# A change to a kernel

A Trainium2 kernel in raw Bass. Each change is traced through the code before it is run; then its result is given, and at the end why.

## The reference

~~~python
import numpy as np
import jax
import jax.numpy as jnp
def _softmax(x, axis=-1):
    return jax.nn.softmax(x, axis=axis)
def _gelu(x):
    return jax.nn.gelu(x, approximate=True)
def _silu(x):
    return jax.nn.silu(x)
def _sigmoid(x):
    return jax.nn.sigmoid(x)
def _layernorm(x, axis=-1, eps=1e-05):
    m = jnp.mean(x, axis=axis, keepdims=True)
    v = jnp.var(x, axis=axis, keepdims=True)
    return (x - m) / jnp.sqrt(v + eps)
def _scatter_add(tgt, idx, src, axis=0):
    return tgt.at[idx].add(src)
def _segment_sum(src, seg, n):
    return jax.ops.segment_sum(src, seg, n)
kernel_name = 'mk_gnn_ffn_d1_gnn_r64_52285f'
def setup_inputs(seed: int=0):
    np.random.seed(seed)
    _w = jnp.asarray
    def _rec_inputs():
        import jax
        import jax.numpy as jnp
        _gk = jax.random.key(seed)
        x = -0.000125 + 0.9999 * jax.random.normal(jax.random.fold_in(_gk, 1), (1024, 512), jnp.float32)
        src = jax.random.randint(jax.random.fold_in(_gk, 2), (16384,), 0, 1024, jnp.int32)
        dst = jax.random.randint(jax.random.fold_in(_gk, 3), (16384,), 0, 1024, jnp.int32)
        _o = jnp.argsort(dst, stable=True)
        src = src[_o]
        dst = dst[_o]
        edge_weight = jax.random.uniform(jax.random.fold_in(_gk, 12), (16384,), jnp.float32, 0.0, 0.999998)
        return (x, src, dst, edge_weight)
    x, src, dst, edge_weight = _rec_inputs()
    def _L0_gnn_setup():
        import jax, jax.numpy as jnp
        import numpy as np
        N_NODES = 1024
        key = jax.random.key(seed)
        k1, k2, k3, k4, k5 = jax.random.split(key, 5)
        in_dim, out_dim, n_edges = (512, 512, 8192)
        H = jax.random.normal(k1, (N_NODES, in_dim), dtype=jnp.float32)
        stdv = 1.0 / np.sqrt(out_dim)
        W = jax.random.uniform(k2, (in_dim, out_dim), minval=-stdv, maxval=stdv, dtype=jnp.float32)
        bias = jnp.zeros((out_dim,), dtype=jnp.float32)
        edge_row = jax.random.randint(k3, (n_edges,), 0, N_NODES, dtype=jnp.int32)
        edge_col = jax.random.randint(k4, (n_edges,), 0, N_NODES, dtype=jnp.int32)
        edge_val = jax.random.uniform(k5, (n_edges,), dtype=jnp.float32)
        return {'H': H, 'W': W, 'bias': bias, 'edge_row': edge_row, 'edge_col': edge_col, 'edge_val': edge_val}
    _L0_gnn_all = _L0_gnn_setup()
    _L0_gnn_in = {k: v for k, v in _L0_gnn_all.items() if k in ('W', 'bias')}
    del _L0_gnn_all
    def _L0_ffn_setup():
        import jax, jax.numpy as jnp
        import numpy as np
        B, S, D = (1, 64, 512)
        E, K, H = (64, 2, 256)
        HS = 32
        EPS = 1e-05
        key = jax.random.key(seed)
        ks = jax.random.split(key, 16)
        n = lambda k, shp, s=0.02: jax.random.normal(k, shp, dtype=jnp.float32) * s
        return {'x': jax.random.normal(ks[0], (B, S, D), dtype=jnp.float32), 'Wg': n(ks[1], (E, D)), 'bg': n(ks[2], (E,)), 'gamma': 1.0 + n(ks[3], (E, D)), 'beta': n(ks[4], (E, D)), 'W1': n(ks[5], (E, D, H)), 'b1': n(ks[6], (E, H)), 'W3': n(ks[7], (E, D, H)), 'b3': n(ks[8], (E, H)), 'W2': n(ks[9], (E, H, D)), 'b2': n(ks[10], (E, D)), 'gs': 1.0 + n(ks[11], (D,)), 'bs': n(ks[11], (D,)), 'Ws1': n(ks[12], (D, HS)), 'bs1': n(ks[12], (HS,)), 'Ws3': n(ks[13], (D, HS)), 'bs3': n(ks[13], (HS,)), 'Ws2': n(ks[14], (HS, D)), 'bs2': n(ks[15], (D,))}
    _L0_ffn_all = _L0_ffn_setup()
    _L0_ffn_in = {k: v for k, v in _L0_ffn_all.items() if k in ('Wg', 'bg', 'gamma', 'beta', 'W1', 'b1', 'W3', 'b3', 'W2', 'b2', 'gs', 'bs', 'Ws1', 'bs1', 'Ws3', 'bs3', 'Ws2', 'bs2')}
    del _L0_ffn_all
    return {'x': x, 'src': src, 'dst': dst, 'edge_weight': edge_weight, 'L0_gnn_W': _L0_gnn_in['W'], 'L0_gnn_bias': _L0_gnn_in['bias'], 'L0_ffn_Wg': _L0_ffn_in['Wg'], 'L0_ffn_bg': _L0_ffn_in['bg'], 'L0_ffn_gamma': _L0_ffn_in['gamma'], 'L0_ffn_beta': _L0_ffn_in['beta'], 'L0_ffn_W1': _L0_ffn_in['W1'], 'L0_ffn_b1': _L0_ffn_in['b1'], 'L0_ffn_W3': _L0_ffn_in['W3'], 'L0_ffn_b3': _L0_ffn_in['b3'], 'L0_ffn_W2': _L0_ffn_in['W2'], 'L0_ffn_b2': _L0_ffn_in['b2'], 'L0_ffn_gs': _L0_ffn_in['gs'], 'L0_ffn_bs': _L0_ffn_in['bs'], 'L0_ffn_Ws1': _L0_ffn_in['Ws1'], 'L0_ffn_bs1': _L0_ffn_in['bs1'], 'L0_ffn_Ws3': _L0_ffn_in['Ws3'], 'L0_ffn_bs3': _L0_ffn_in['bs3'], 'L0_ffn_Ws2': _L0_ffn_in['Ws2'], 'L0_ffn_bs2': _L0_ffn_in['bs2']}
def reference(x, src, dst, edge_weight, L0_gnn_W, L0_gnn_bias, L0_ffn_Wg, L0_ffn_bg, L0_ffn_gamma, L0_ffn_beta, L0_ffn_W1, L0_ffn_b1, L0_ffn_W3, L0_ffn_b3, L0_ffn_W2, L0_ffn_b2, L0_ffn_gs, L0_ffn_bs, L0_ffn_Ws1, L0_ffn_bs1, L0_ffn_Ws3, L0_ffn_bs3, L0_ffn_Ws2, L0_ffn_bs2):
    import jax
    import jax.numpy as jnp
    def _L0_gnn_ref(H, W, bias, edge_row, edge_col, edge_val):
        import jax, jax.numpy as jnp
        import numpy as np
        N_NODES = 1024
        HW = H @ W
        msgs = edge_val[:, None] * HW[edge_col]
        out = jax.ops.segment_sum(msgs, edge_row, num_segments=N_NODES)
        out = out + bias
        return jax.nn.relu(out)
    def _L0_ffn_ref(x, Wg, bg, gamma, beta, W1, b1, W3, b3, W2, b2, gs, bs, Ws1, bs1, Ws3, bs3, Ws2, bs2):
        import jax, jax.numpy as jnp
        import numpy as np
        B, S, D = (1, 64, 512)
        E, K, H = (64, 2, 256)
        HS = 32
        EPS = 1e-05
        shape = x.shape
        xt = x.reshape(-1, D)
        T = xt.shape[0]
        scores = jax.nn.sigmoid(xt @ Wg.T + bg)
        w, idx = jax.lax.top_k(scores, K)
        w = w / w.sum(-1, keepdims=True)
        cw = jnp.zeros((T, E), xt.dtype).at[jnp.arange(T)[:, None], idx].add(w)
        mu = xt.mean(-1, keepdims=True)
        var = ((xt - mu) ** 2).mean(-1, keepdims=True)
        nx = (xt - mu) * jax.lax.rsqrt(var + EPS)
        W1p = gamma[:, :, None] * W1
        b1p = b1 + jnp.einsum('ed,edh->eh', beta, W1)
        W3p = gamma[:, :, None] * W3
        b3p = b3 + jnp.einsum('ed,edh->eh', beta, W3)
        h1 = jnp.einsum('td,edh->eth', nx, W1p) + b1p[:, None, :]
        h3 = jnp.einsum('td,edh->eth', nx, W3p) + b3p[:, None, :]
        h = jax.nn.silu(h1) * h3
        hw = h * cw.T[:, :, None]
        y = jnp.einsum('eth,ehd->td', hw, W2) + cw @ b2
        nxs = nx * gs + bs
        hs = jax.nn.silu(nxs @ Ws1 + bs1) * (nxs @ Ws3 + bs3)
        z = hs @ Ws2 + bs2
        return (y + z).reshape(shape)
    x = x + _L0_gnn_ref(_layernorm(x, axis=-1), L0_gnn_W, L0_gnn_bias, src, dst, edge_weight)
    x = x + _L0_ffn_ref(_layernorm(x, axis=-1)[None], L0_ffn_Wg, L0_ffn_bg, L0_ffn_gamma, L0_ffn_beta, L0_ffn_W1, L0_ffn_b1, L0_ffn_W3, L0_ffn_b3, L0_ffn_W2, L0_ffn_b2, L0_ffn_gs, L0_ffn_bs, L0_ffn_Ws1, L0_ffn_bs1, L0_ffn_Ws3, L0_ffn_bs3, L0_ffn_Ws2, L0_ffn_bs2)[0]
    return x
_drawn_inputs = setup_inputs
def setup_inputs(seed=0):
    import zlib
    import numpy as np
    out = dict(_drawn_inputs(seed))
    spreads = {'L0_gnn_bias': (0.0, 0.1)}
    factors = {'L0_ffn_Wg': 2.8,
     'L0_ffn_bg': 8.0,
     'L0_ffn_gamma': 8.0,
     'L0_ffn_beta': 8.0,
     'L0_ffn_W1': 3.243,
     'L0_ffn_b1': 8.0,
     'L0_ffn_W3': 3.181,
     'L0_ffn_b3': 8.0,
     'L0_ffn_W2': 3.184,
     'L0_ffn_b2': 5.57,
     'L0_ffn_gs': 8.0,
     'L0_ffn_bs': 8.0,
     'L0_ffn_Ws1': 6.345,
     'L0_ffn_bs1': 8.0,
     'L0_ffn_Ws3': 6.176,
     'L0_ffn_bs3': 8.0,
     'L0_ffn_Ws2': 6.207,
     'L0_ffn_bs2': 3.941}
    for name, (base, spread) in spreads.items():
        noise = np.random.default_rng([zlib.crc32(name.encode()), seed]).standard_normal(out[name].shape)
        drawn = base * np.exp(spread * noise) if base else spread * noise
        out[name] = jnp.asarray(drawn.astype(out[name].dtype))
    for name, factor in factors.items():
        out[name] = (out[name] * factor).astype(out[name].dtype)
    return out
~~~

## The kernel

This version passes the check below. Parts that the changes do not touch are left out, as marked.

~~~python
import numpy as np
import concourse.bass as bass
from concourse import mybir
from contextlib import ExitStack
N, D = 1024, 512
EDGES = 16384
EXPERTS, HID, HS = 64, 256, 32
EPS = 1e-5
P = 128
NB = N // P
DC = D // P
HC = HID // P
# ... lines 13 to 15 left out
CAP = 80
ROUNDS = -(-N // CAP)
LIST = ROUNDS * CAP
REC = 4
RING = 8
GROUPS = EXPERTS // RING
XG, AHEAD = 8, 6
YS = 4
NOWHERE = 60000.0
def moe_gnn(nc, x, src, dst, ew, W, bias, Wg, bg, gamma, beta, W1, b1, W3, b3, W2, b2,
# ... lines 26 to 29 left out
    AX = mybir.AxisListType.X
    ds = bass.ds
    ctx = ExitStack()
    with ctx:
        def sb(name, shape, dt=f32):
            return ctx.enter_context(nc.sbuf_tensor(name, shape, dt))
        def sem(name):
            return ctx.enter_context(nc.semaphore(name))
# ... lines 38 to 42 left out
        X = sb("X", [P, NB, D])
        A = sb("A", [P, (N + WIN) * 8])
        HW = sb("HW", [P, NB, D])
        GW = sb("GW", [P, DC, D])
        osl = sb("osl", [P, 2, 8, P])
        M = sb("M", [P, 2, QUAD, P])
        xh = sb("xh", [P, 2, D])
        xhT = sb("xhT", [P, 2, DC, P])
        AT = sb("AT", [P, 2, NB, P])
        eT = sb("eT", [P, 3, P])
        wrow = sb("wrow", [1, 2 * P])
        wbase = wrow[:, P:2 * P].bitcast(i32)
        rounds_sb = sb("rounds_sb", [1, 2], i32)
        ident = sb("ident", [P, P])
        ones = sb("ones", [P, P])
# ... lines 58 to 64 stand in the diff
        gT = sb("gT", [P, DC, EXPERTS])
        bT = sb("bT", [P, DC, EXPERTS])
# ... lines 67 to 73 stand in the diff
        raw_b13 = AT[0:64, 1, 4:8, :]
        edge_src, edge_dst = xhT[:, 0, 0, :].bitcast(i32), xhT[:, 0, 1, :].bitcast(i32)
        edge_w = xhT[:, 0, 2, :]
        d8 = xhT[:, 0, 3, :].bitcast(i32)
# ... lines 78 to 80 left out
        slof = xhT[:, 1, 3, :]
        Ws = HW[:, NB - 1, 0:4 * 64].rearrange("p (c n) -> p c n", c=DC)
        Wsb = HW[:, NB - 1, 4 * 64:8 * 64].rearrange("p (c n) -> p c n", c=DC)
        sentinel = HW[:, 0:5, :].rearrange("p b d -> p (b d)")[:, 0:EXPERTS * LIST * REC // P]
# ... lines 85 to 91 stand in the diff
        vr = route_buf[:, 1536:1664]
        er = route_buf[:, 1664:1760]
        sg = route_buf[:, 1760:1856]
        oh = [GW[:, 0, 128 * i:128 * i + 128].rearrange("p (k e) -> p k e", k=2) for i in range(2)]
        Mk = [GW[:, 1, 64 * i:64 * i + 64] for i in range(2)]
        C = GW[:, 1, 128:192]
        tb = GW[:, 1, 192:256]
        junk = GW[:, 1, 256:320]
# ... lines 100 to 108 stand in the diff
        ysb = [late[0:CAP, o + 512 * i:o + 512 * i + 512] for i in range(YS)]
        o += 512 * YS
        xe = [late[:, o + 320 * i:o + 320 * i + 320].rearrange("p (c t) -> p c t", c=DC) for i in range(2)]
        o += 640
        sl = [late[:, o + 160 * i:o + 160 * i + 160].rearrange("p (m t) -> p m t", m=HC) for i in range(2)]
        o += 320
        hT = [late[:, o + 160 * i:o + 160 * i + 160].rearrange("p (m t) -> p m t", m=HC) for i in range(2)]
        o += 320
        L = late[0:EXPERTS, o:o + CAP * REC]
        o += CAP * REC
        TOK = late[0:CAP, o:o + 64].bitcast(i32)
        DROW = late[0:CAP, o + 64:o + 128].bitcast(i32)
        CW = late[0:CAP, o + 128:o + 192]
        idx_g = late[0:CAP, o + 192:o + 192 + RING + AHEAD].bitcast(i32)
        idx_s = late[0:CAP, o + 208:o + 208 + RING].bitcast(i32)
# ... lines 124 to 132 stand in the diff
        pos = small[:, 114:116]
        key8 = [small[:, 120 + 32 * i:128 + 32 * i] for i in range(2)]
        w8 = [small[:, 128 + 32 * i:136 + 32 * i] for i in range(2)]
        rec = small[:, 192:192 + NB * 2 * REC].rearrange("p (s k a) -> p s k a", k=2, a=REC)
        mn, mx, nwin = small[:, 136:137], small[:, 137:138], small[:, 138:139]
        spanf, spani = small[:, 139:140], small[:, 140:141].bitcast(i32)
        st6 = small[:, 142:148]
        rowz = GW[0:1, 0, 384:448]
# ... lines 141 to 147 stand in the diff
        x_in = [sem(f"x_in{i}") for i in range(4)]
        late_in = sem("late_in")
        consts = sem("consts")
        sentinel_out = sem("sentinel_out")
# ... lines 152 to 159 left out
        raw_evac = sem("raw_evac")
# ... lines 161 to 169 left out
        key_copied, osl_chain, m_pool = sem("key_copied"), sem("osl_chain"), sem("m_pool")
        osl_ready = sem("osl_ready")
        m_ready = sem("m_ready")
        quad_done = [sem("first_quad_done"), sem("second_quad_done")]
# ... lines 174 to 195 stand in the diff
        list_in, list_ps, list_ready = sem("list_in"), sem("list_ps"), sem("list_ready")
        list_tok = sem("list_tok")
        idx_copied = sem("idx_copied")
        xg_in = [sem(f"xg_in{i}") for i in range(XG)]
        xe_ps, xe_ready, h_ps, sl_ready, hT_ready, y_ps, y_ready = (sem(s) for s in (
            "xe_ps", "xe_ready", "h_ps", "sl_ready", "hT_ready", "y_ps", "y_ready"))
        y_out = [sem(f"y_out{i}") for i in range(YS)]
        fin_in = [sem(f"fin_in{i}") for i in range(NB)]
# ... lines 204 to 208 left out
        W1v = W1.rearrange("e (p c) h -> e p (c h)", c=DC)
        W3v = W3.rearrange("e (p c) h -> e p (c h)", c=DC)
# ... lines 211 to 213 left out
        def _(sp):
# ... lines 215 to 222 left out
            sp.dma_start(gs4[:, 0, :], gs.rearrange("(p c) -> p c", c=DC)).then_inc(small_in, 16)
            sp.dma_start(gs4[:, 1, :], bs.rearrange("(p c) -> p c", c=DC)).then_inc(small_in, 16)
            sp.dma_start(bc[:, 0:64], bg.partition_broadcast(P)).then_inc(small_in, 16)
            sp.dma_start(bc[:, 64:96], bs1.partition_broadcast(P)).then_inc(small_in, 16)
            sp.dma_start(bc[:, 96:128], bs3.partition_broadcast(P)).then_inc(small_in, 16)
            sp.dma_start(Ws[:, :, 0:32], Ws1.rearrange("(p c) n -> p c n", c=DC)).then_inc(ws_in, 16)
            sp.dma_start(Ws[:, :, 32:64], Ws3.rearrange("(p c) n -> p c n", c=DC)).then_inc(ws_in, 16)
            xv = x.rearrange("(b p) d -> p b d", p=P)
            for i in range(4):
                sp.dma_start(X[:, 2 * i:2 * i + 2, :], xv[:, 2 * i:2 * i + 2, :]).then_inc(x_in[i], 16)
            sp.dma_start(GW[:, :, :], W.rearrange("(p c) n -> p c n", c=DC)).then_inc(gw_in, 16)
# ... lines 234 to 242 left out
            sp.dma_start(biasB, bias.partition_broadcast(P)).then_inc(late_in, 16)
            sp.dma_start(stackB[0:64, :], b2).then_inc(late_in, 16)
            sp.dma_start(stackB[64:96, :], Ws2).then_inc(late_in, 16)
            sp.dma_start(stackB[96:97, :], bs2.unsqueeze(0)).then_inc(late_in, 16)
# ... lines 247 to 256 stand in the diff
                with sp.Fori(0, GROUPS - 1) as g:
                    for u in range(RING):
                        used = sp.snap(r * EXPERTS + g * RING + (u + 1))
                        e = sp.snap(g * RING + (RING + u))
                        sp.wait_ge(y_ps, used)
                        w = W1.rearrange("e (p c) h -> e p (c h)", c=DC)
                        load_expert(e, u)
                with sp.If(r + 1 < R2):
                    for u in range(RING):
                        used = sp.snap(r * EXPERTS + (EXPERTS - RING + u + 1))
# ... lines 267 to 274 left out
            for s in range(NB):
                sp.wait_ge(fin_ready, s + 1)
                sp.dma_start(out[s * P:(s + 1) * P, :], X[:, s, :]).then_inc(out_done, 16)
            sp.wait_ge(out_done, 16 * NB)
        @block.gpsimd
        def _(pool):
            g = nc.gpsimd
            g.memset(ones[:, :], 1.0).then_inc(consts, 1)
# ... lines 283 to 289 left out
            g.memset(mhalf[:, :], -0.5).then_inc(consts, 1)
# ... lines 291 to 333 left out
            def link(ins):
                pool_n[0] += 1
                ins.then_inc(pool_chain, 1)
                pool.wait_ge(pool_chain, pool_n[0])
            def scatter_records(s):
                pool.wait_ge(rec_ready, s + 1)
# ... lines 340 to 344 left out
            pool.wait_ge(edges_ready, 3)
            link(g.affine_select(out=before, in_=ones[:, :], pattern=[[1, P]], compare_op=ALU.is_gt,
                                 fill=0.0, base=0, channel_multiplier=-1))
# ... lines 348 to 369 stand in the diff
            pool.wait_ge(tokens_ready, 1)
            R2 = pool.value_load(rounds_sb[0:1, 1:2], min_val=1, max_val=ROUNDS)
            def gather(col, b):
# ... lines 373 to 379 left out
            with pool.Fori(0, R2) as r:
# ... lines 381 to 387 left out
                def group(gi, first, last):
# ... lines 389 to 394 left out
                    if not first:
                        for b in range(YS):
                            pool.wait_ge(y_out[b], (r * (EXPERTS // YS) + gi * (RING // YS)) * 16)
# ... lines 398 to 401 left out
                    for u in range(RING):
                        if not (last and u >= RING - AHEAD):
                            if not first or u + AHEAD >= XG:
                                pool.wait_ge(xe_ps, base + (u + AHEAD - XG + 1))
# ... lines 406 to 414 left out
                for b in range(YS):
                    pool.wait_ge(y_out[b], (r + 1) * (16 * EXPERTS // YS))
        @block.scalar
        def _(act):
# ... lines 419 to 421 left out
            a.copy(R[:, :, 0:64], bank[2][:, 0:256].rearrange("p (c e) -> p c e", c=DC)).then_inc(raw_evac, 1)
            a.copy(gT[:, :, :].rearrange("p c e -> p (c e)"), bank[2][:, 256:512]).then_inc(raw_evac, 1)
            act.wait_ge(raw_transposed, 2)
            a.copy(bT[:, :, :].rearrange("p c e -> p (c e)"), bank[3][:, 0:256]).then_inc(raw_evac, 1)
            a.copy(b13T[:, :, :, :].rearrange("p a m e -> p (a m e)"), bank[3][:, 256:512]).then_inc(raw_evac, 1)
            act.wait_ge(stats_ready, 1)
            a.activation(stdv, mv[:, :, 1], ACT.Sqrt, bias=eps_c[:, :]).then_inc(std_ready, 1)
# ... lines 429 to 432 left out
            def one_hots(half, j, h, first):
# ... lines 434 to 439 left out
                a.activation(osl[:, h % 2, :, :], osl[:, h % 2, :, :], ACT.Relu, scale=-1.0, bias=1.0).then_inc(osl_ready, 1)
            def x_transposed(g, u):
                act.wait_ge(xhT_ps, g + 1)
                a.copy(xhT[:, u, :, :].rearrange("p c n -> p (c n)"), bank[4 + u][:, :]).then_inc(xhT_ready, 1)
            def x_times_w(g, u):
                act.wait_ge(hw_ps, g + 1)
                a.copy(HW[:, ds(g, 1), :].rearrange("p a n -> p (a n)"), bank[6 + u][:, :]).then_inc(hw_ready, 1)
# ... lines 447 to 460 left out
            x_times_w(NB - 1, 1)
            with act.If(R1 > 1):
                with act.Fori(1, R1) as r:
# ... lines 464 to 495 stand in the diff
                def group(g, first):
                    base = r * EXPERTS + g * RING
                    def silu(u):
                        act.wait_ge(h_ps, base + u + 1)
                        for m in range(HC):
                            ins = a.activation(sl[u % 2][:, m, :], bank[2 + u % 2][:, m * CAP:(m + 1) * CAP], ACT.Silu,
                                               bias=b13T[:, 0, m, ds(g * RING + u, 1)])
                        ins.then_inc(sl_ready, 1)
                    def result(u):
                        act.wait_ge(y_ps, base + u + 1)
                        if not first or u >= YS:
                            act.wait_ge(y_out[u % YS], (r * (EXPERTS // YS) + g * (RING // YS) + u // YS) * 16)
                        a.activation(ysb[u % YS], bank[6 + u % 2][0:CAP, :], ACT.Copy,
                                     scale=CW[:, ds(g * RING + u, 1)]).then_inc(y_ready, 1)
# ... lines 510 to 519 left out
        def _(dve):
            v = nc.vector
            chain = [0]
            def link(ins):
                chain[0] += 1
                ins.then_inc(dve_chain, 1)
                dve.wait_ge(dve_chain, chain[0])
            def mark(ins):
                chain[0] += 1
                ins.then_inc(dve_chain, 1)
                return chain[0]
            def need(*marks):
                dve.wait_ge(dve_chain, max(marks))
# ... lines 533 to 549 left out
            v.tensor_scalar(nwin, spani, 1.0, None, ALU.add).then_inc(edge_prepped, 1)
# ... lines 551 to 567 left out
            def sum_pair(r, j, with_x):
                if with_x:
                    for u in range(2):
                        b = j * 2 + u
                        v.tensor_scalar(xh[:, u, :], X[:, ds(b, 1), :].rearrange("p a n -> p (a n)"),
                                        mv[:, ds(b, 1), 0], rstd[:, ds(b, 1)],
                                        ALU.subtract, ALU.mult).then_inc(xh_ready, 1)
                done = dve.snap((r * (NB // 2) + j) * 4)
                added = dve.snap(done * (2 * QUAD))
                def bases(q):
                    _, at = nc.values_load_multi_w_load_instructions(
                        wbase[0:1, ds(j * 32 + QUAD * q, QUAD)], engines=[mybir.EngineType.DVE],
                        min_val=0, max_val=8 * N, skip_runtime_bounds_check_because="DVE bounded them by min and the keys are >= 0")
                    return at
                def sums(q, at):
                    dve.wait_ge(quad_done[q % 2], done + (q // 2 + 1))
                    for k in range(QUAD):
                        to = A[:, ds(at[k], P)]
                        dve.wait_ge(a_chain, added + (QUAD * q + k + 1))
                        v.tensor_tensor(to, to, bank[2 + q % 2][:, k * P:(k + 1) * P], ALU.add).then_inc(a_chain, 1)
                for q in range(8):
                    t, k = j * 32 + (QUAD * q + QUAD - 1), QUAD - 1
                    v.tensor_scalar(M[:, q % 2, k, :], iota[:, :], eT[:, 0, ds(t, 1)], eT[:, 2, ds(t, 1)],
                                    ALU.is_equal, ALU.mult).then_inc(m_ready, 1)
# ... lines 592 to 598 left out
            with dve.If(more > 1):
                with dve.Fori(1, R1) as r:
                    w = dve.snap(r * 3)
                    v.tensor_scalar(eT[:, 0, :], eT[:, 0, :], float(P), None, ALU.subtract).then_inc(win_chain, 1)
                    v.tensor_scalar(wrow[:, 0:P], wrow[:, 0:P], float(P), None, ALU.add).then_inc(win_chain, 1)
                    dve.wait_ge(win_chain, w - 1)
                    v.tensor_scalar(wbase, wrow[:, 0:P], float(8 * N), None, ALU.min).then_inc(win_chain, 1)
                    dve.wait_ge(win_chain, w)
                    hold(dve)
                    with dve.Fori(0, NB // 2) as j:
                        sum_pair(r, j, False)
# ... lines 610 to 625 stand in the diff
                    dve.wait_ge(late_in, 64)
                link(v.tensor_tensor(tmp, bank[4 + s % 2][:, :], biasB, ALU.add))
                v.scalar_tensor_tensor(X[:, s, :], tmp, 0.0, X[:, s, :], ALU.max, ALU.add).then_inc(x1_ready, 1)
                dve.wait_ge(x1_ready, s + 1)
                link(v.bn_stats(st6, X[:, s, :]))
                v.bn_aggr(mv1[:, s, :], st6).then_inc(mv1_ready, 1)
            def route(t):
# ... lines 633 to 645 stand in the diff
                c_m8 = mark(v.max(m8, sg[:, 0:64]))
                c_hs = mark(v.tensor_tensor(hsig, vr[:, 64:96], sg[:, 64:96], ALU.mult))
                need(c_m8)
                c_i8 = mark(v.max_index(i8, m8, sg[:, 0:64]))
                c_ss = mark(v.tensor_tensor(ssum, m8[:, 0:1], m8[:, 1:2], ALU.add))
                need(c_hs, c_i8)
                c_id = mark(v.tensor_copy(idf[i], i8[:, 0:2]))
                mark(v.tensor_tensor(stack[i][:, 64:96], hsig, vr[:, 96:128], ALU.mult))
                need(c_ss, c_id)
                c_rs = mark(v.reciprocal(rsum, ssum))
                c_oh = mark(v.tensor_tensor(oh[i], iota[:, 0:64].unsqueeze(1).broadcast_to([P, 2, 64]),
                                            idf[i].unsqueeze(2).broadcast_to([P, 2, 64]), ALU.is_equal))
                need(c_rs)
                c_cw = mark(v.tensor_scalar(cw, m8[:, 0:2], rsum, None, ALU.mult))
                need(c_oh)
                mark(v.tensor_tensor(Mk[i], oh[i][:, 0, :], oh[i][:, 1, :], ALU.add))
                need(c_cw)
                link(v.tensor_scalar(weighted, oh[i][:, 0, :], rec[:, t, 0, 2:3], None, ALU.mult))
                v.scalar_tensor_tensor(stack[i][:, 0:64], oh[i][:, 1, :], rec[:, t, 1, 2:3], weighted,
                                       ALU.mult, ALU.add).then_inc(stack_ready, 1)
            def rank(t):
                i = t % 2
                dve.wait_ge(rank_ps, t + 1)
                v.tensor_copy(stackT[i], bank[7][0:97, 0:P]).then_inc(stackT_ready, 1)
                for k in range(2):
                    c_pos = mark(v.tensor_tensor_reduce(out=junk if k else tb, in0=oh[i][:, k, :], in1=bank[7][:, 128:192],
                                                        scale=1.0, scalar=0.0, op0=ALU.mult, op1=ALU.add,
                                                        accum_out=pos[:, k:k + 1]))
                mark(v.tensor_tensor(C, C, Mk[i], ALU.add))
                need(c_pos)
# ... lines 676 to 706 stand in the diff
                dve.wait_ge(list_ps, r + 1)
                v.tensor_copy(TOK, bank[6][0:CAP, 0:64])
                v.tensor_copy(DROW, bank[6][0:CAP, 64:128])
                v.tensor_copy(CW, bank[6][0:CAP, 128:192]).then_inc(list_ready, 1)
                def rows(gi, u, count):
                    dve.wait_ge(xe_ps, count)
                    b = u % 2
                    for c in range(DC):
                        e = gi * RING + u
                        ins = v.tensor_scalar(xe[b][:, c, :], bank[b][:, c * CAP:(c + 1) * CAP], gT[:, c, ds(e, 1)],
# ... lines 717 to 719 left out
                def group(gi, last):
                    base = r * EXPERTS + gi * RING
                    for u in range(RING):
# ... lines 723 to 725 left out
                        for m in range(HC):
                            ins = v.scalar_tensor_tensor(hT[u % 2][:, m, :], bank[4 + u % 2][:, m * CAP:(m + 1) * CAP],
# ... lines 728 to 733 left out
                for i in range(YS):
                    dve.wait_ge(y_out[i], (r + 1) * (16 * EXPERTS // YS))
            for s in range(NB):
                dve.wait_ge(fin_in[s], 16)
                link(v.tensor_tensor(X[:, s, :], X[:, s, :], yfin[:, s, 0, :], ALU.add))
                v.tensor_tensor(X[:, s, :], X[:, s, :], yfin[:, s, 1, :], ALU.add).then_inc(fin_ready, 1)
        @block.tensor
        def _(pe):
# ... lines 742 to 751 left out
            for i, raw in enumerate((raw_wg, raw_g, raw_b)):
                flat = raw.rearrange("e c d -> e (c d)")
                for c in range(DC):
                    ins = t.transpose(bank[2 + i // 2][:, (i % 2) * 256 + 64 * c:(i % 2) * 256 + 64 * c + 64],
                                      flat[:, c:c + DC * (P - 1) + 1:DC], id64)
                if i == 1:
                    ins.then_inc(raw_transposed, 1)
# ... lines 759 to 771 stand in the diff
            pe.wait_ge(gw_in, 16)
            def pair(r, j, with_x):
                half = pe.snap((r * (NB // 2) + j) * 4)
                quad = pe.snap(half * 2)
                for u in range(2):
                    if with_x:
                        pe.wait_ge(xh_ready, j * 2 + u + 1)
                        for c in range(DC):
                            ins = t.transpose(bank[4 + u][:, c * P:(c + 1) * P], xh[:, u, c:c + DC * (P - 1) + 1:DC], ident[:, :])
# ... lines 781 to 804 left out
            def transpose_a(s):
                for k in range(NB):
                    ins = t.transpose(bank[2 * (s % 2) + k // 4][:, (k % 4) * P:(k % 4 + 1) * P], A3[:, k * P:(k + 1) * P, s], ident[:, :])
                    if k % 4 == 3:
# ... lines 809 to 816 stand in the diff
                    ins = t.matmul(bank[4 + s % 2][:, :], AT[:, s % 2, k, :], HW[:, k, :], start=(k == 0), stop=(k == NB - 1))
                if ks[-1] == NB - 1:
# ... lines 819 to 826 stand in the diff
            def route(b):
                pe.wait_ge(nxT_ready, b + 1)
                if b >= 1:
                    pe.wait_ge(rec_ready, b)
                for c in range(DC):
                    ins = t.matmul(bank[7][:, 0:P], nxT[b % 2][:, c, :], R[:, c, :], start=(c == 0), stop=(c == DC - 1))
                ins.then_inc(route_ps, 1)
            def rank(b):
                pe.wait_ge(stack_ready, b + 1)
                t.transpose(bank[7][0:97, 0:P], stack[b % 2], ident[:, :])
# ... lines 837 to 866 stand in the diff
            with pe.Fori(0, R2) as r:
                pe.wait_ge(list_in, (r + 1) * 16)
                hold(pe)
                for a in range(3):
                    ins = t.transpose(bank[6][0:CAP, 64 * a:64 * a + 64], L[:, a:a + REC * (CAP - 1) + 1:REC], ident[0:64, 0:64])
                ins.then_inc(list_ps, 1)
                def rows(u, count):
                    pe.wait_ge(xg_in[u % XG], count * 16)
                    for c in range(DC):
# ... lines 876 to 907 left out
                pe.wait_ge(y_ready, (r + 1) * EXPERTS)
# ... lines 909 to 926 left out
~~~

## The check

Each version is built for the chip and then run in the instruction-level simulator with its race detector on. The run must end, and the outputs must be finite and agree with the reference within bounds. A version can fail by a data race, a semaphore race, a deadlock, NaN or inf, wrong values, a read of memory that it has not written, or a refusal by the build. The simulator fills memory that was never written with NaN and refuses most reads of bytes that still belong to an earlier tile. The race detector takes semaphore waits and drains, with what follows from them, as order. Queue order serves between TensorE's matmuls and transposes, except in the row-tile case below; on another engine it does not order a compute instruction's write after an earlier compute instruction's read, whatever the distance. It also counts as data races, when nothing orders them, two engines on one PSUM bank and 32-partition quadrant, reads included; two matmuls from different row tiles of one tiling mode into one bank and quadrant; and two Pool instructions in which different Q7 cores both read or both write the same 16 partitions, the cores being counted from each operand's start partition. A wait on an engine's compute instruction covers its earlier compute instructions. Most reads of SBUF or PSUM bytes last written under another tensor's name are refused, padding included.

## Change 1, to the kernel above

~~~diff
--- before.py
+++ after.py
@@ -58,7 +58,7 @@
         iota = sb("iota", [P, P])
         tokcol = sb("tokcol", [P, 1])
         eps_c = sb("eps_c", [P, 1])
-        mhalf = sb("mhalf", [P, 1])
+        mhalf = sb("mhalf", [P, 2])
         stats = sb("stats", [P, 6 * NB])
         mv = sb("mv", [P, NB, 2])
         rstd = sb("rstd", [P, NB])
@@ -67,7 +67,6 @@
         b13T = sb("b13T", [P, 2, HC, EXPERTS])
         R = sb("R", [P, DC, P])
         bc = sb("bc", [P, P])
-        rowWg = sb("rowWg", [P, EXPERTS])
         gs4 = sb("gs4", [P, 2, DC])
         small = sb("small", [P, 256])
         raw_wg, raw_g, raw_b = AT[0:64, 0, 0:4, :], AT[0:64, 0, 4:8, :], AT[0:64, 1, 0:4, :]
@@ -85,7 +84,6 @@
         biasB = M[:, 0, :, :].rearrange("p a b -> p (a b)")
         stackB = M[0:97, 1, :, :].rearrange("p a b -> p (a b)")
         route_buf = osl[:, :, :, :].rearrange("p a b c -> p (a b c)")
-        xt = route_buf[:, 0:512]
         nx = [route_buf[:, 512:1024], xh[:, 0, :]]
         tmp = route_buf[:, 1024:1536]
         nxT = [xhT[:, i, :, :] for i in range(2)]
@@ -100,9 +98,9 @@
         hsig = GW[:, 1, 320:352]
         slot = GW[:, 1, 352:352 + 2 * NB].bitcast(i32).rearrange("p (s k) -> p s k", k=2)
         weighted = GW[:, 1, 384:448]
-        stack = [GW[:, 2, 128 * i:128 * i + 97] for i in range(2)]
+        stack = [route_buf[:, 128 * i:128 * i + 97] for i in range(2)]
         before = GW[:, 0, 256:384]
-        stackT = [GW[0:97, 3, 128 * i:128 * i + 128] for i in range(2)]
+        stackT = [GW[0:97, 2 + i // 4, 128 * (i % 4):128 * (i % 4) + 128] for i in range(NB)]
         late = A[:, :]
         xg = [late[0:CAP, 512 * i:512 * i + 512] for i in range(XG)]
         o = 512 * XG
@@ -124,9 +122,9 @@
         yfin = w13[:, 0:4, :, :, :].rearrange("p r a c h -> p (r a c h)").rearrange(
             "p (s k d) -> p s k d", s=NB, k=2)
         mv1 = small[:, 0:16].rearrange("p (s a) -> p s a", a=2)
-        mv2 = small[:, 16:32].rearrange("p (s a) -> p s a", a=2)
-        ve1, r1, nm1 = small[:, 32:40], small[:, 40:48], small[:, 48:56]
-        ve2, r2, nm2, s2 = small[:, 56:64], small[:, 64:72], small[:, 72:80], small[:, 80:88]
+        ve = small[:, 16:32].rearrange("p (s a) -> p s a", a=2)
+        rs = small[:, 32:48].rearrange("p (s a) -> p s a", a=2)
+        nm, ratio = small[:, 48:56], small[:, 56:64]
         m8, i8 = small[:, 88:96], small[:, 96:104].bitcast(u32)
         idf = [small[:, 104 + 2 * i:106 + 2 * i] for i in range(2)]
         ssum, rsum = small[:, 108:109], small[:, 109:110]
@@ -141,7 +139,7 @@
         caps = rowz[0:1, 0:ROUNDS]
         over = rowz[0:1, 16:16 + ROUNDS]
         most, nround = rowz[0:1, 32:33], rowz[0:1, 33:34]
-        stdv = ve2
+        stdv = small[:, 64:72]
         bank = [ctx.enter_context(nc.psum_tensor(f"bank{i}", [P, 512], f32)) for i in range(8)]
         edges_in, gw_in, raw_in, small_in, ws_in = (sem(s) for s in (
             "edges_in", "gw_in", "raw_in", "small_in", "ws_in"))
@@ -174,22 +172,19 @@
         a_chain = sem("a_chain")
         win_chain = sem("win_chain")
         at_ps = sem("at_ps")
-        at_act = sem("at_act")
-        at_dve = sem("at_dve")
+        at_ready = sem("at_ready")
         out_ps = sem("out_ps")
         x1_ready = sem("x1_ready")
-        mv1_ready, mv2_ready, r1_ready, r2_ready = (sem(s) for s in (
-            "mv1_ready", "mv2_ready", "r1_ready", "r2_ready"))
-        xt_ready, nx_ready = sem("xt_ready"), sem("nx_ready")
+        mv1_ready, nm_ready, ratio_ready, nx_ready = (sem(s) for s in (
+            "mv1_ready", "nm_ready", "ratio_ready", "nx_ready"))
         nx_out = [sem(f"nx_out{i}") for i in range(2)]
         nxT_ps, nxT_ready = sem("nxT_ps"), sem("nxT_ready")
         route_ps, vr_ready, er_ready = sem("route_ps"), sem("vr_ready"), sem("er_ready")
-        stack_ready, rank_ps, stackT_ready, rank_read = (sem(s) for s in (
-            "stack_ready", "rank_ps", "stackT_ready", "rank_read"))
+        stack_ready, rank_ps, stackT_ready = (sem(s) for s in (
+            "stack_ready", "rank_ps", "stackT_ready"))
         z_ps, z_added = sem("z_ps"), sem("z_added")
         rec_ready = sem("rec_ready")
         rec_out = [sem(f"rec_out{i}") for i in range(2)]
-        count_ready, count_ps = sem("count_ready"), sem("count_ps")
         tokens_ready = sem("tokens_ready")
         xg_clear = sem("xg_clear")
         w_in = [sem(f"w_in{i}") for i in range(RING)]
@@ -247,10 +242,10 @@
             for s in range(NB):
                 sp.wait_ge(nx_ready, s + 1)
                 sp.dma_start(nx_rows[s * P:(s + 1) * P, :], nx[s % 2]).then_inc(nx_out[s % 2], 16)
+            sp.wait_ge(tokens_ready, 1)
+            R2 = sp.value_load(rounds_sb[0:1, 1:2], min_val=1, max_val=ROUNDS)
             for i in range(2):
                 sp.wait_ge(rec_out[i], 32 * NB // 2)
-            sp.wait_ge(tokens_ready, 1)
-            R2 = sp.value_load(rounds_sb[0:1, 1:2], min_val=1, max_val=ROUNDS)
             lists = slots.rearrange("(e n) r -> e (n r)", e=EXPERTS)
             with sp.Fori(0, R2) as r:
                 sp.dma_start(L, lists[:, ds(r * (CAP * REC), CAP * REC)]).then_inc(list_in, 16)
@@ -348,22 +343,18 @@
             for s in range(NB + 2):
                 if s < NB:
                     pool.wait_ge(mv1_ready, s + 1)
-                    c = slice(s, s + 1)
-                    link(g.tensor_scalar(ve1[:, c], mv1[:, s, 1:2], EPS, None, ALU.add))
-                    link(g.tensor_tensor(r1[:, c], ve1[:, c], mhalf[:, :], ALU.pow))
-                    link(g.tensor_tensor(nm1[:, c], mv1[:, s, 0:1], r1[:, c], ALU.mult))
-                    g.tensor_scalar(nm1[:, c], nm1[:, c], -1.0, None, ALU.mult).then_inc(r1_ready, 1)
+                    g.tensor_scalar(ve[:, s, 0:1], mv1[:, s, 1:2], 1.0 + EPS, EPS * EPS, ALU.mult, ALU.add)
+                    link(g.tensor_scalar(ve[:, s, 1:2], mv1[:, s, 1:2], EPS, None, ALU.add))
+                    link(g.tensor_tensor(rs[:, s, :], ve[:, s, :], mhalf[:, :], ALU.pow))
+                    link(g.tensor_tensor(nm[:, s:s + 1], mv1[:, s, 0:1], rs[:, s, 0:1], ALU.mult))
+                    g.tensor_scalar(nm[:, s:s + 1], nm[:, s:s + 1], -1.0, None, ALU.mult).then_inc(nm_ready, 1)
+                    link(g.tensor_tensor(ratio[:, s:s + 1], ve[:, s, 0:1], rs[:, s, 0:1], ALU.mult))
+                    g.tensor_tensor(ratio[:, s:s + 1], ratio[:, s:s + 1], rs[:, s, 1:2], ALU.mult).then_inc(ratio_ready, 1)
+                if s == NB - 1:
+                    pool.wait_ge(at_ps, 2 * NB)
+                    g.memset(late[0:CAP, 0:512 * XG], 0.0).then_inc(xg_clear, 1)
                 if s >= 2:
                     scatter_records(s - 2)
-                if s < NB:
-                    pool.wait_ge(mv2_ready, s + 1)
-                    link(g.tensor_scalar(ve2[:, c], mv2[:, s, 1:2], EPS, None, ALU.add))
-                    link(g.tensor_tensor(r2[:, c], ve2[:, c], mhalf[:, :], ALU.pow))
-                    link(g.tensor_tensor(s2[:, c], ve2[:, c], r2[:, c], ALU.mult))
-                    link(g.tensor_tensor(nm2[:, c], mv2[:, s, 0:1], r2[:, c], ALU.mult))
-                    g.tensor_scalar(nm2[:, c], nm2[:, c], -1.0, None, ALU.mult).then_inc(r2_ready, 1)
-            pool.wait_ge(at_ps, 2 * NB)
-            g.memset(late[0:CAP, 0:512 * XG], 0.0).then_inc(xg_clear, 1)
             pool.wait_ge(xg_clear, 1)
             pool.wait_ge(nx_out[0], 16 * NB // 2)
             pool.wait_ge(nx_out[1], 16 * NB // 2)
@@ -464,32 +455,31 @@
                     with act.Fori(0, NB // 2) as j:
                         for h in range(4):
                             one_hots((r * (NB // 2) + j) * 4, j, h, False)
-            def at_half(s):
-                act.wait_ge(at_ps, 2 * s + 1)
-                a.copy(AT[:, s % 2, 0:4, :].rearrange("p k n -> p (k n)"), bank[2 * (s % 2)][:, :]).then_inc(at_act, 1)
-            at_half(0)
+            def copy_a(s):
+                if s >= 2:
+                    act.wait_ge(out_ps, s - 1)
+                for k in range(2):
+                    act.wait_ge(at_ps, 2 * s + k + 1)
+                    a.copy(AT[:, s % 2, 4 * k:4 * k + 4, :].rearrange("p k n -> p (k n)"),
+                           bank[2 * (s % 2) + k][:, :]).then_inc(at_ready, 1)
+            copy_a(0)
             for s in range(NB + 2):
                 if s + 1 < NB:
-                    if s >= 1:
-                        act.wait_ge(out_ps, s)
-                    at_half(s + 1)
+                    copy_a(s + 1)
                 if s >= 2:
-                    t = s - 2
-                    act.wait_ge(vr_ready, t + 1)
+                    act.wait_ge(vr_ready, s - 1)
                     a.activation(er, er, ACT.Exp, scale=-1.0).then_inc(er_ready, 1)
                 if 1 <= s <= NB:
                     t = s - 1
+                    act.wait_ge(nm_ready, t + 1)
+                    if t >= 2:
+                        act.wait_ge(nx_out[t % 2], 16 * (t // 2))
+                        act.wait_ge(nxT_ps, t - 1)
+                    a.activation(nx[t % 2], X[:, t, :], ACT.Identity, scale=rs[:, t, 0:1], bias=nm[:, t:t + 1]).then_inc(nx_ready, 1)
                     act.wait_ge(nxT_ps, t + 1)
+                    if t >= 2:
+                        act.wait_ge(route_ps, t - 1)
                     a.copy(nxT[t % 2].rearrange("p c n -> p (c n)"), bank[6][:, :]).then_inc(nxT_ready, 1)
-                if s < NB:
-                    act.wait_ge(r1_ready, s + 1)
-                    a.activation(xt, X[:, s, :], ACT.Identity, scale=r1[:, s:s + 1], bias=nm1[:, s:s + 1]).then_inc(xt_ready, 1)
-                    act.wait_ge(xt_ready, s + 1)
-                    act.wait_ge(r2_ready, s + 1)
-                    if s >= 2:
-                        act.wait_ge(nx_out[s % 2], 16 * (s // 2))
-                        act.wait_ge(nxT_ps, s - 1)
-                    a.activation(nx[s % 2], xt, ACT.Identity, scale=r2[:, s:s + 1], bias=nm2[:, s:s + 1]).then_inc(nx_ready, 1)
             act.wait_ge(tokens_ready, 1)
             R2 = act.value_load(rounds_sb[0:1, 1:2], min_val=1, max_val=ROUNDS)
             with act.Fori(0, R2) as r:
@@ -610,16 +600,12 @@
             dve.wait_ge(a_chain, R1 * TILES + 1)
             dve.wait_ge(hw_ps, NB)
             dve.wait_ge(sums_done, 1)
-            link(v.tensor_copy(rowWg[:, :], bank[1][:, 256:320]))
-            link(v.tensor_tensor(bc[:, 64:128], bc[:, 64:128], bank[1][:, 320:384], ALU.add))
+            link(v.tensor_tensor(bc[:, 64:128], bc[:, 64:128], bank[1][:, 256:320], ALU.add))
             v.memset(C, 0.0).then_inc(edges_ready, 1)
             dve.wait_ge(edges_ready, 2)
             for i in range(2):
                 ins = v.memset(stack[i][:, 96:97], 1.0)
             ins.then_inc(edges_ready, 1)
-            def at_half(s):
-                dve.wait_ge(at_ps, 2 * s + 2)
-                v.tensor_copy(AT[:, s % 2, 4:8, :].rearrange("p k n -> p (k n)"), bank[2 * (s % 2) + 1][:, :]).then_inc(at_dve, 1)
             def relu_add(s):
                 dve.wait_ge(out_ps, s + 1)
                 if s == 0:
@@ -633,13 +619,10 @@
                 i = t % 2
                 cw = rec[:, t, :, 2]
                 dve.wait_ge(route_ps, t + 1)
-                c_tb = mark(v.scalar_tensor_tensor(tb, rowWg[:, :], mv2[:, t, 0:1], bc[:, 0:64], ALU.mult, ALU.add))
+                dve.wait_ge(ratio_ready, t + 1)
                 mark(v.tensor_tensor(vr[:, 64:128], bank[7][:, 64:128], bc[:, 64:128], ALU.add))
-                need(c_tb)
-                link(v.scalar_tensor_tensor(vr[:, 0:64], bank[7][:, 0:64], s2[:, t:t + 1], tb, ALU.mult, ALU.add))
+                link(v.scalar_tensor_tensor(vr[:, 0:64], bank[7][:, 0:64], ratio[:, t:t + 1], bc[:, 0:64], ALU.mult, ALU.add))
                 v.tensor_scalar(er, vr[:, 0:96], -87.0, None, ALU.max).then_inc(vr_ready, 1)
-                if t >= 1:
-                    add_shared(t - 1)
                 dve.wait_ge(er_ready, t + 1)
                 link(v.tensor_scalar(er, er, 1.0, None, ALU.add))
                 link(v.reciprocal(sg, er))
@@ -676,31 +659,20 @@
                 v.scalar_tensor_tensor(slot[:, t, :], idf[i], float(LIST), pos, ALU.mult, ALU.add).then_inc(rec_ready, 1)
             def add_shared(t):
                 dve.wait_ge(z_ps, t + 1)
-                v.tensor_tensor(X[:, t, :], X[:, t, :], bank[6][:, :], ALU.add).then_inc(z_added, 1)
-            at_half(0)
-            for s in range(NB + 3):
-                if s + 1 < NB:
-                    if s >= 1:
-                        dve.wait_ge(out_ps, s)
-                    at_half(s + 1)
-                if 2 <= s < NB + 2:
+                v.tensor_tensor(X[:, t, :], X[:, t, :], bank[t % 4][:, :], ALU.add).then_inc(z_added, 1)
+            for s in range(1, NB + 2):
+                if s <= NB:
+                    relu_add(s - 1)
+                if s >= 2:
                     route(s - 2)
-                if s < NB:
-                    relu_add(s)
-                if 2 <= s < NB + 2:
                     rank(s - 2)
-                    if s == NB + 1:
-                        link(v.tensor_scalar(caps, iota[0:1, 0:ROUNDS], float(CAP), None, ALU.mult))
-                        dve.wait_ge(count_ps, 1)
-                        link(v.tensor_reduce(most, bank[5][0:1, 0:64], AX, ALU.max))
-                        link(v.tensor_scalar(over, caps, most, None, ALU.is_lt))
-                        link(v.tensor_reduce(nround, over, AX, ALU.add))
-                        v.tensor_copy(rounds_sb[0:1, 1:2], nround).then_inc(tokens_ready, 1)
-                if s < NB:
-                    dve.wait_ge(xt_ready, s + 1)
-                    link(v.bn_stats(st6, xt))
-                    v.bn_aggr(mv2[:, s, :], st6).then_inc(mv2_ready, 1)
-            add_shared(NB - 1)
+            link(v.tensor_scalar(caps, iota[0:1, 0:ROUNDS], float(CAP), None, ALU.mult))
+            link(v.tensor_reduce(most, bank[7][0:1, 256:320], AX, ALU.max))
+            link(v.tensor_scalar(over, caps, most, None, ALU.is_lt))
+            link(v.tensor_reduce(nround, over, AX, ALU.add))
+            v.tensor_copy(rounds_sb[0:1, 1:2], nround).then_inc(tokens_ready, 1)
+            for s in range(NB):
+                add_shared(s)
             dve.wait_ge(tokens_ready, 1)
             R2 = dve.value_load(rounds_sb[0:1, 1:2], min_val=1, max_val=ROUNDS)
             with dve.Fori(0, R2) as r:
@@ -759,13 +731,10 @@
             for c in range(2 * HC):
                 ins = t.transpose(bank[3][:, 256 + 64 * c:320 + 64 * c], raw_b13[:, c, :], id64)
             ins.then_inc(raw_transposed, 1)
-            pe.wait_ge(raw_evac, 4)
             pe.wait_ge(wsb_ready, 1)
             pe.wait_ge(edges_ready, 1)
             for c in range(DC):
-                t.matmul(bank[1][:, 256:320], ones[:, :], R[:, c, 0:64], start=(c == 0), stop=(c == DC - 1))
-            for c in range(DC):
-                ins = t.matmul(bank[1][:, 320:384], ones[:, :], Wsb[:, c, :], start=(c == 0), stop=(c == DC - 1))
+                ins = t.matmul(bank[1][:, 256:320], ones[:, :], Wsb[:, c, :], start=(c == 0), stop=(c == DC - 1))
             ins.then_inc(sums_done, 1)
             pe.wait_ge(edges_ready, 1)
             R1 = pe.value_load(rounds_sb[0:1, 0:1], min_val=1, max_val=N // WIN)
@@ -809,8 +778,7 @@
                         ins.then_inc(at_ps, 1)
             def sum_messages(s, ks):
                 if ks[0] == 0:
-                    pe.wait_ge(at_act, s + 1)
-                    pe.wait_ge(at_dve, s + 1)
+                    pe.wait_ge(at_ready, 2 * s + 2)
                     if s >= 2:
                         pe.wait_ge(x1_ready, s - 1)
                 for k in ks:
@@ -819,8 +787,8 @@
                     ins.then_inc(out_ps, 1)
             def transpose_nx(b):
                 pe.wait_ge(nx_ready, b + 1)
-                if b >= 2:
-                    pe.wait_ge(z_added, b - 1)
+                if b >= 1:
+                    pe.wait_ge(nxT_ready, b)
                 for c in range(DC):
                     ins = t.transpose(bank[6][:, c * P:(c + 1) * P], nx[b % 2][:, c:c + DC * (P - 1) + 1:DC], ident[:, :])
                 ins.then_inc(nxT_ps, 1)
@@ -837,30 +805,41 @@
                 t.matmul(bank[7][:, 128:192], before, Mk[b % 2], start=True, stop=False)
                 if b >= 1:
                     pe.wait_ge(rec_ready, b)
-                t.matmul(bank[7][:, 128:192], ones[:, :], C, start=False, stop=True).then_inc(rank_ps, 1)
+                ins = t.matmul(bank[7][:, 128:192], ones[:, :], C, start=False, stop=True)
+                if b == NB - 1:
+                    t.matmul(bank[7][0:1, 256:320], ones[:, 0:1], Mk[b % 2], start=True, stop=False)
+                    ins = t.matmul(bank[7][0:1, 256:320], ones[:, 0:1], C, start=False, stop=True)
+                ins.then_inc(rank_ps, 1)
             def shared(b):
                 pe.wait_ge(stackT_ready, b + 1)
-                pe.wait_ge(nxT_ready, min(b + 2, NB))
-                t.matmul(bank[6][:, :], stackT[b % 2], stackB, start=True, stop=True).then_inc(z_ps, 1)
+                if b >= 4:
+                    pe.wait_ge(z_added, b - 3)
+                t.matmul(bank[b % 4][:, :], stackT[b], stackB, start=True, stop=True).then_inc(z_ps, 1)
             transpose_a(0)
-            for s in range(NB + 3):
+            for s in range(NB):
                 if s + 1 < NB:
                     transpose_a(s + 1)
-                if s < NB:
-                    sum_messages(s, range(0, 4))
-                if s >= 3:
-                    shared(s - 3)
-                if 2 <= s < NB + 2:
+                if s >= 2:
+                    sum_messages(s, range(0, 2))
                     route(s - 2)
-                if s < NB:
-                    sum_messages(s, range(4, 8))
-                if 1 <= s <= NB:
+                    sum_messages(s, range(2, 8))
+                else:
+                    sum_messages(s, range(0, 8))
+                if s >= 1:
                     transpose_nx(s - 1)
-                if 2 <= s < NB + 2:
+                if s >= 2:
                     rank(s - 2)
-                    if s == NB + 1:
-                        pe.wait_ge(rec_ready, NB)
-                        t.matmul(bank[5][0:1, 0:64], ones[:, 0:1], C, start=True, stop=True).then_inc(count_ps, 1)
+            pe.wait_ge(at_ready, 2 * NB)
+            route(NB - 2)
+            for b in range(3):
+                shared(b)
+            transpose_nx(NB - 1)
+            rank(NB - 2)
+            route(NB - 1)
+            shared(3)
+            rank(NB - 1)
+            for b in range(4, NB):
+                shared(b)
             pe.wait_ge(z_added, NB)
             pe.wait_ge(tokens_ready, 1)
             R2 = pe.value_load(rounds_sb[0:1, 1:2], min_val=1, max_val=ROUNDS)
~~~

### Trace

1. The hunks, in order.
   - `mhalf` grows to [P, 2]. `rowWg` and `xt` go.
   - `stack` moves from GW chunk 2 to `route_buf` 0:256, and `stackT` becomes eight buffers over GW chunks 2 and 3.
   - `small` is relaid: `ve` 16:32, `rs` 32:48, `nm` 48:56, `ratio` 56:64, `stdv` 64:72.
   - Semaphores: `at_ready` replaces two, `nm_ready` and `ratio_ready` are new, and the count semaphores go.
   - SP reads `R2` before waiting on `rec_out`.
   - Pool has one set of statistics, and the xg memset moves to s = 7.
   - ACT does both AT halves and one normalisation.
   - DVE drops its AT half and the second statistics, and defers `add_shared` to the end.
   - PE drops `raw_evac` and the Wg row sum. The shared product goes to banks 0 to 3, the count to bank 7 columns 256:320, and the loop is rescheduled.

2. Algebra. With variance v, the first norm gives xt = (x-m)/sqrt(v+e). Its mean is 0 up to rounding and its variance is v/(v+e). The second norm is then (x-m)/sqrt(v(1+e)+e²). `ve[...,0]` is `mult 1.0 + EPS, add EPS * EPS`, which is that radicand, and `rs` is its power -0.5. The router needs xt = nx·sqrt(ve0)/sqrt(v+e) = nx·ve0·rs0·rs1, which is the two-step `ratio`. The bias add with `bc[:, 0:64]` stays, and the dropped `mu2 * rowWg` is zero up to rounding. The values hold.

3. Pool chain. The first `tensor_scalar` has no increment, but the `link` on the second waits for a later Pool instruction, which covers it. `pow` reads `ve[:, s, :]` and `mhalf[:, :]`, both [P, 2]; `g.memset(mhalf[:, :], -0.5)` fills both columns. `nm` is linked before its in-place negate, and `ratio` likewise. All operands are SBUF and start at partition 0, so each Q7 core keeps its own partitions. ACT waits `nm_ready` t+1, which follows `rs`. DVE waits `ratio_ready` t+1.

4. Overlaps. GW chunk 0 holds oh 0:256, before 256:384 and rowz 384:448. Chunk 1 holds Mk, C, tb, junk, hsig, slot and weighted up to 448. `stackT` i = 0..3 fills chunk 2 and i = 4..7 fills chunk 3, columns 0:512, with nothing else there. In `route_buf`, stack takes 0:97 and 128:225, nx[0] 512:1024, tmp 1024:1536, and the rest starts at 1536. `small` 64:72 is free below m8 at 88.

5. Does `memset(stack[i][:, 96:97])` land while PE still reads `osl`? DVE waits `quad_done` before each quad's additions, and then `a_chain` at R1·TILES+1. The products consuming osl are therefore finished, and ACT's writes precede them through `osl_ready`. The bytes keep the tensor name `osl`. Columns 0:64 and 64:96 are rewritten by DVE before `stack_ready`, so all 97 columns read are written. Closed, subject to the omitted product lines.

6. The removed `pe.wait_ge(raw_evac, 4)`. The remaining bank 1 product reads `Wsb`, guarded by `wsb_ready`, and `ones`. R columns 0:64 are next read in `route(0)`, behind `nxT_ready`, an ACT increment after the raw copies. Banks 2 and 3 are next written by the quad products, which need ACT's one-hots in osl; those follow the raw copies on ACT. The PE wait itself is in omitted lines, but no product can be correct without it. DVE now reads bank 1 256:320, exactly the 64 columns summed.

7. AT pipeline. For s = 0, ACT waits `at_ps` 1 and 2 and raises `at_ready` to 2; PE waits 2. For s = 2, ACT waits `out_ps` 1 before rewriting AT[:, 0], which product 0 read. For s = 7 it waits `out_ps` 6, `at_ps` 15 and 16, giving `at_ready` 16. `transpose_a(s+1)` rewrites the bank pair that held s-1, and `sum_messages(s-1)` already waited `at_ready` 2s. Banks 4 and 5 are guarded by `x1_ready` s-1.

8. Bank 6 and nx. `transpose_nx(b)` waits `nxT_ready` b, so the copy of b-1 has ended. ACT rewrites nx[t%2] after `nx_out` 16·(t//2) and `nxT_ps` t-1. At t = 2 only one DMA on `nx_out[0]` can be outstanding, since the next needs `nx_ready` 3; 16 is thus unambiguous. nxT is rewritten after `route_ps` t-1, which follows the route that read it.

9. Bank 7. `route(b)` waits `rec_ready` b, after DVE's reads in `rank(b-1)`. `rank(b)` waits `stack_ready` b+1, after both `vr` reads. At b = 7 the count uses Mk[1] plus C before its last addition, which equals the old full C. Its `start=True` clears written-bits of a bank whose earlier group is finished; the Trainium skill (PSUM) says bits are cleared, not data. `rank_ps` now sits on the last count matmul, so DVE's update of C and its read of 256:320 are both ordered.

10. DVE reuse. `st6` is read by `bn_aggr` and rewritten one block later; the next `relu_add` has a `link` on a later instruction, which covers it. `tmp` is covered by `x1_ready` s+1. `vr[:, 64:128]` is only marked, but the following `link` waits past it before `er` is formed. `tb` has no cross-block reader left.

11. Is there a deadlock at the first trips? PE runs T0, T1, S0, T2, S1, N0. N0 needs nx 0: ACT at s = 1 copies 2 (`out_ps` 1, `at_ps` 6) and then waits `nm_ready` 1, fed by `relu_add(0)`. PE at s = 2 issues T3, part of S2, and route 0. ACT at s = 2 copies 3, runs exp 0 after DVE's `relu_add(1)` and route 0, then makes nx 1. PE does N1 and rank 0. No cycle.

12. Middle, s = 5: N4 needs nx 4, after exp 3, after route 3, which PE issued earlier in that trip. S5 needs `x1_ready` 4 from `relu_add(3)`, done at DVE s = 4. The end: `at_ready` 16 comes at ACT s = 6. Route 6 needs `nxT_ready` 7 and `rec_ready` 6. N7 needs exp 6, after DVE route 6. Route 7 needs `rec_ready` 7 from rank 6. Rank 7 needs exp 7 at ACT s = 9. Shared 4 needs `z_added` 1, and DVE reaches that after the token step, which needs only `rank_ps` 8. It drains.

13. Shared banks. The first write to bank 0 follows `at_ready` 16, so ACT's copies have ended. Shared b ≥ 4 waits `z_added` b-3, the addition on the same bank. Each `stackT` is written once. `stackB` is ready through DVE's `late_in` 64 before its stackT writes. The expert phase waits `z_added` 8.

14. The moved memset writes A 0:4096 after `at_ps` 16, the last transpose of A. `ratio_ready` 8 is issued before it, so it blocks no producer that PE needs. `xg_clear` is waited before gathers. The SP swap is harmless: DVE raises `tokens_ready` without a printed need for `rec_out`, and L is still loaded after both. An omitted body of `scatter_records` cannot be checked, but the records are kept per block.

15. Weighing. No fault was found. The riskiest new accesses are `stack` in the old one-hot buffer, closed by `quad_done` before the last additions, and the shared product in banks 0 to 3, closed by `pe.wait_ge(at_ready, 2 * NB)` and `z_added`. A remaining doubt is the removed `raw_evac` wait, resting on ACT order and an omitted PE wait. The forecast is a pass.

Verdict before the run: it passes the check (chance of passing: 88 in 100).

### Result

The version gave wrong values.

~~~text
output 0 (1024, 512): relative error 1.085e+00 (under 2e-2 is asked for); farthest at (230, 156): 515.0338745117188 for -2184.111083984375
~~~

## Trying a fix

The message reports finite output 0 with relative error 1.085e+00, farthest at (230, 156): 515.03 for -2184.11. Row 230 lies in block 1. Change 1 made `stackT` eight buffers and let PE's `shared(b)` read `stackT[b]`, but DVE's `rank(t)` still writes `stackT[i]` with `i = t % 2`. Buffers 2 to 7 keep words of W in GW, so blocks 2 to 7 multiply those. `shared(0)` and `shared(1)` follow `route(NB - 2)`, whose `rec_ready` 6 lets `rank` 0 to 5 overwrite first: block 1 gets block 5's weights. Step 13's "Each `stackT` is written once" is false. The writer needs index `t`; a modulo-two reader would lose deferred blocks. `stack[i]`, `oh[i]` and `Mk[i]` remain pairs, rightly indexed.

~~~diff
--- before.py
+++ after.py
@@ -650,5 +650,5 @@
                 i = t % 2
                 dve.wait_ge(rank_ps, t + 1)
-                v.tensor_copy(stackT[i], bank[7][0:97, 0:P]).then_inc(stackT_ready, 1)
+                v.tensor_copy(stackT[t], bank[7][0:97, 0:P]).then_inc(stackT_ready, 1)
                 for k in range(2):
                     c_pos = mark(v.tensor_tensor_reduce(out=junk if k else tb, in0=oh[i][:, k, :], in1=bank[7][:, 128:192],
~~~

Each block's transposed stack now stays in its own buffer until `shared(b)`, which waits `stackT_ready` b+1. The eight buffers fill GW chunks 2 and 3, columns 0:512, and use no more space. DVE first writes there after `hw_ps` NB, hence after the products that read W. Increment counts are unchanged, so no new wait arises. A second fault in the router algebra could have been hidden, but its recount holds. A pass is expected. Chance of passing: 94 in 100.

The patched version passed the check.

The run confirms that indexing the writer by `t` cures the fault, with no wait added; the output came within bounds. The patched version was not run on a chip. It gives up no overlap and no part of the change: eight buffers and deferred shared products stay. The router algebra, which the forecast held in doubt, passed along with the rest.

## Why change 1 failed

A semaphore count orders a reader after a number of writes; it does not say which address each write filled. With one slot per block, writer and reader have to name a slot by the same index. This follows from the code's own indexing.

Before the change `stackT[b % 2]` matched the writer's `t % 2`. The stale bytes carried the name GW and were finite, so neither NaN nor a refused read appeared. A chip would compute the same wrong products.

The trace in hindsight. Step 13 went wrong: "Each `stackT` is written once." It took the eight-entry list and the reader `stackT[b]` as proof of eight writes, and never quoted the writer. The kernel prints that writer in `rank`, under `i = t % 2`, and no hunk of change 1 touches the line. Running t = 0, 1, 2 gives indices 0, 1, 0, while `shared(2)` reads index 2.

Step 4 checked only that the eight buffers overlap nothing else, not who fills them. Its remark "with nothing else there" also passes over the loaded W in chunks 2 and 3. The doubt carried into step 15, the removed `raw_evac` wait, was not the fault: the patched version passes without that wait.

To carry over. When a change turns a two-slot buffer into one slot per block, quote the writer's index as well as the reader's and run both for the third block. A matching semaphore count does not show that the slots match.
